# A change to a kernel

A Trainium2 kernel in Tile for eight cores. Each change is traced through the code before it is run; then its result is given, and at the end why.

## The inputs

From the reference program:

~~~python
kernel_name = 'mk_adj_resnorm_d1_adj_r2_c4870f'
_drawn_inputs = setup_float32
def setup_float32(seed: int=0):
    np.random.seed(seed)
    _w = jnp.asarray
    def _rec_inputs():
        import jax
        import jax.numpy as jnp
        _gk = jax.random.key(0)
        x = -0.001547 + 1.001 * jax.random.normal(jax.random.fold_in(_gk, 1), (1354, 64), jnp.float32)
        _w = (1.0 + jnp.arange(1354, dtype=jnp.float32)) ** (-0.5)
        _w = _w / _w.mean()
        _pij = jnp.clip(0.0118168 * _w[:, None] * _w[None, :], 0.0, 1.0)
        _a = jax.random.uniform(jax.random.fold_in(_gk, 2), (1354, 1354)) < _pij
        _a = jnp.logical_or(_a, jnp.eye(1354, dtype=bool))
        _af = _a.astype(jnp.float32)
        _af = _af * jax.random.uniform(jax.random.fold_in(_gk, 3), (1354, 1354), jnp.float32, 0.05, 1)
        adj = _af
        return (x, adj)
    x, adj = _rec_inputs()
    def _L0_gnn_setup():
        import jax, jax.numpy as jnp
        import numpy as np
        def _laplacian(A):
            d = jnp.sum(A, axis=-1)
            dinv = 1.0 / jnp.sqrt(d)
            return A * dinv[:, None] * dinv[None, :]
        def _poly(A, theta):
            t = jax.nn.sigmoid(theta)
            N = A.shape[-1]
            P = jnp.eye(N, dtype=A.dtype)
            seg = P
            for i in range(theta.shape[0]):
                seg = seg @ A
                P = P + seg * t[i]
            return P
        key = jax.random.key(0)
        k1, k2, k3, k4 = jax.random.split(key, 4)
        N, DIN, DOUT, K_CHEB = (2048, 64, 64, 2)
        return {'x': jax.random.normal(k1, (N, DIN), dtype=jnp.float32), 'A': jax.random.uniform(k2, (N, N), dtype=jnp.float32), 'theta': jax.random.normal(k3, (K_CHEB,), dtype=jnp.float32), 'W': jax.random.normal(k4, (DOUT, DIN), dtype=jnp.float32) / np.float32(np.sqrt(DIN)), 'b': jnp.zeros((DOUT,), dtype=jnp.float32), 'k': 4}
    _L0_gnn_all = _L0_gnn_setup()
    _L0_gnn_in = {k: v for k, v in _L0_gnn_all.items() if k in ('theta', 'W', 'b')}
    del _L0_gnn_all
    return {'x': x, 'adj': adj, 'L0_gnn_theta': _L0_gnn_in['theta'], 'L0_gnn_W': _L0_gnn_in['W'], 'L0_gnn_b': _L0_gnn_in['b']}
def setup_float32(seed=0):
    import zlib
    import numpy as np
    out = dict(_drawn_inputs(seed))
    spreads = {'L0_gnn_b': (0.0, 0.1)}
    factors = {'L0_gnn_theta': 64.0}
    for name, (base, spread) in spreads.items():
        noise = np.random.default_rng([zlib.crc32(name.encode()), seed]).standard_normal(out[name].shape)
        drawn = base * np.exp(spread * noise) if base else spread * noise
        out[name] = jnp.asarray(drawn.astype(out[name].dtype))
    for name, factor in factors.items():
        out[name] = (out[name] * factor).astype(out[name].dtype)
    return out
def setup_inputs():
    return {k: jnp.asarray(v).astype(jnp.bfloat16) for k, v in setup_float32(0).items()}
~~~

## The kernel

This version passes the check below.

~~~python
import numpy as np
import concourse.bass as bass
from concourse import mybir
BF = mybir.dt.bfloat16
F32 = mybir.dt.float32
ALU = mybir.AluOpType
ACTF = mybir.ActivationFunctionType
ET = mybir.EngineType
N = 1354
R = 176
NT = 11
NB = 11
HB = (80, 96)
HO = (0, 80)
CH = [(0, 256), (256, 512), (512, 768), (768, 1024), (1024, 1280), (1280, N)]
def input_shard_spec():
    return {}
def kernel(tc, ins, outs):
    nc = tc.nc
    x, A, theta, W, bias, out = (
        ins["x"], ins["adj"], ins["L0_gnn_theta"], ins["L0_gnn_W"], ins["L0_gnn_b"], outs[0],
    )
    G8 = [list(range(8))]
    sync = mybir.DependencyInfo(mybir.DependencyClass.Sync, mybir.DependencyReason.DATA)
    tab = np.zeros((8, 128, 16), np.float32)
    for r in range(8):
        for m in range(16):
            tab[r, 16 * r + m, m] = 1.0
    tabd = nc.inline_tensor(tab.reshape(1024, 16), name="rank_rows")
    pid = nc.sync.partition_id()
    apid = nc.scalar.partition_id()
    with tc.sbuf_pool(name="sb", bufs=1) as sb, tc.psum_pool(name="ps", bufs=2) as pp, tc.psum_pool(name="pT", bufs=1) as pT:
        def ps(shape, dt=F32):
            return pp.tile(shape, dt, tag="ps", name="ps")
        def st(shape, dt, name):
            return sb.tile(shape, dt, name=name)
        Aa = st([128, NT, N], BF, "Aa")
        own = st([96, 2, 8 * R], BF, "own")
        AT = st([128, NT, R], BF, "AT")
        L = st([128, NT, R], BF, "L")
        E = st([128, 16], F32, "E")
        junk = st([96, 2, N], BF, "junk")
        ident = st([128, 128], BF, "ident")
        idf = st([128, 128], F32, "idf")
        zz = st([128, 2 * R], BF, "zz")
        xj = st([128, 10, 64], BF, "xj")
        xl = st([74, 64], BF, "xl")
        xT = st([64, NB, 128], BF, "xT")
        xWf = st([128, NB, 64], F32, "xWf")
        xWm = st([128, NB], F32, "xWm")
        xW = st([128, NB, 64], BF, "xW")
        Wt = st([64, 64], BF, "Wt")
        WT = st([64, 64], BF, "WT")
        xo = st([96, 2, 64], BF, "xo")
        bb = st([96, 64], BF, "bb")
        xb = st([96, 2, 64], F32, "xb")
        xbm = st([96, 2], F32, "xbm")
        th = st([128, 2], BF, "th")
        tt = st([128, 2], F32, "tt")
        eps = st([96, 1], F32, "eps")
        warm = st([96, 1], F32, "warm")
        Gt = [st([128, 2, R], F32, f"G{i}") for i in range(6)]
        St = [st([128, 2, R], BF, f"S{i}") for i in range(6)]
        dk = st([128, NT], F32, "dk")
        sdk = st([128, NT], F32, "sdk")
        dinv = st([128, NT], F32, "dinv")
        lk = st([128, NT], F32, "lk")
        u0 = st([128, NT, 2], BF, "u0")
        yk = st([128, 2, NT], F32, "yk")
        wk = st([128, 2, NT], F32, "wk")
        drow = st([1, R], F32, "drow")
        ysb = st([2, R], F32, "ysb")
        wsb = st([2, R], F32, "wsb")
        wso = st([2, R], F32, "wso")
        res = st([96, 2, 64], BF, "res")
        every = st([88, 16, 64], BF, "every")
        dp = st([96, 2, 2], F32, "dp")
        dsum = st([96, 2], F32, "dsum")
        dio = st([96, 2], F32, "dio")
        wo = st([96, 2, 2], F32, "wo")
        co = st([96, 2], F32, "co")
        cj = st([128, NB], F32, "cj")
        e = st([128, NB], F32, "e")
        ic3 = st([128, NB, 3], BF, "ic3")
        icT = st([3, NB, 128], BF, "icT")
        t8 = st([96, 2, 8], F32, "t8")
        top = st([96, 2, 6, 8], F32, "top")
        with tc.collective(replica_groups=G8, shared_outs=[dk[:], yk[:], wk[:], every[:]], sems=5) as cc, \
                tc.manual_schedule(engines={ET.PE, ET.Activation, ET.DVE, ET.SP, ET.Pool}):
            s_d, s_y, s_w, s_o, s_p = cc.sems
            nc.vector.memset(eps[:], 1e-5)
            nc.scalar.dma_start(out=th[:], in_=theta[:].partition_broadcast(128))
            nc.scalar.activation(warm[:], eps[:], ACTF.Sigmoid)
            def own_rows(dst, src, eng1, r1):
                v = src[0:1280, :].rearrange("(b m) j -> b m j", m=128)
                ra = nc.s_assert_within(pid * 16 + 1280 - ((pid + 3) >> 3) * 48, 0, 1344,
                                        skip_runtime_bounds_check_because="16 * rank + 1280, 48 less from rank 5 on")
                rb = nc.s_assert_within(r1 * 16 + 1290 - ((r1 + 4) >> 3) * 64, 0, 1348,
                                        skip_runtime_bounds_check_because="16 * rank + 1290, 64 less from rank 4 on")
                nc.sync.dma_start(out=dst[0:80, 0], in_=v[0:5, bass.ds(pid * 16, 16), :])
                eng1.dma_start(out=dst[0:80, 1], in_=v[5:10, bass.ds(r1 * 16, 16), :])
                nc.sync.dma_start(out=dst[80:90, 1], in_=src[bass.ds(ra, 10), :])
                eng1.dma_start(out=dst[90:96, 1], in_=src[bass.ds(rb, 6), :])
            def load_chunk(i, after=None, part=None):
                c0, c1 = CH[i]
                d = []
                if part != 1:
                    d.append(nc.sync.dma_start(out=Aa[:, 0:10, c0:c1], in_=A[0:1280, c0:c1].rearrange("(t p) j -> p t j", p=128)))
                if part != 0:
                    d.append(nc.sync.dma_start(out=Aa[0:74, 10, c0:c1], in_=A[1280:N, c0:c1]))
                if after is not None:
                    tc.add_manual_dep(d[0].ins, after.ins.name, sync,
                                      reason="exchanges go ahead of the rows in the DMA queue")
            own_rows(own[:, :, 0:N], A, nc.scalar, apid)
            nc.sync.dma_start(out=xj[:], in_=x[0:1280, :].rearrange("(p b) f -> p b f", b=10))
            load_chunk(0)
            nc.sync.dma_start(out=E[:], in_=tabd[bass.ds(pid * 128, 128), :])
            nc.gpsimd.memset(ident[:], 0.0)
            nc.gpsimd.affine_select(out=ident[:], in_=ident[:], compare_op=ALU.not_equal, fill=1.0, base=0,
                                    pattern=[[-1, 128]], channel_multiplier=1)
            nc.vector.memset(zz[:], 0.0)
            nc.vector.memset(own[:, :, N:8 * R], 0.0)
            nc.vector.memset(dp[:], 0.5)
            nc.vector.memset(top[:], 0.0)
            nc.vector.memset(t8[:], 0.0)
            nc.vector.memset(wo[:], 0.5)
            nc.vector.tensor_copy(idf[:], ident[:])
            nc.scalar.activation(tt[:], th[:], ACTF.Sigmoid)
            scr = pT.tile([128, 2, R], F32, tag="T5", name="scr")
            Tb = [pT.tile([128, 2, R], F32, tag=f"T{i}", name="T") for i in range(4)]
            def t_zero(c):
                w = 2 if c < 5 else 1
                nc.tensor.matmul(Tb[c][:, 0:w, :], zz[:, 0:128], zz[:, 0:w * R], start=True, stop=False, skip_group_check=True)
            for c in range(4):
                t_zero(c)
            SPL = 830
            for h in range(2):
                m = HB[h]
                nc.vector.tensor_scalar(junk[0:m, h, 0:SPL], own[0:m, h, 0:SPL], 1.0, 0.0, ALU.mult, ALU.add,
                                        accum_out=dp[0:m, h, 0:1])
                nc.scalar.activation(junk[0:m, h, SPL:N], own[0:m, h, SPL:N], ACTF.Copy, accum_out=dp[0:m, h, 1:2])
            nc.vector.tensor_tensor(dsum[:], dp[:, :, 0], dp[:, :, 1], ALU.add)
            nc.scalar.activation(warm[:], eps[:], ACTF.Sqrt)
            def own_t(h, pa, ts):
                m = HB[h]
                for k, t in enumerate(ts):
                    nc.tensor.transpose(pa[:, k, 0:m], own[0:m, h, 128 * t:128 * t + 128], ident[0:m, 0:m])
            def spread(row):
                return row.rearrange("o (b s) -> o s b", s=16)
            def packed(row):
                return row.rearrange("o (s b) -> o s b", s=16)
            pa0 = ps([128, NT, 80], BF)
            own_t(0, pa0, range(11))
            t_zero(1)
            nc.tensor.matmul(Tb[1][:, 0, :], zz[:, 0:128], zz[:, 0:R], start=True, stop=False, skip_group_check=True)
            pa1 = ps([128, 10, 96], BF)
            for k in range(10):
                nc.tensor.transpose(pa1[:, k, :], own[0:96, 1, 128 * k:128 * k + 128], ident[0:96, 0:96])
                if k == 7:
                    pd = scr[0:1, 0, :]
                    for h in range(2):
                        nc.tensor.transpose(pd[:, HO[h]:HO[h] + HB[h]], dsum[0:HB[h], h:h + 1], idf[0:HB[h], 0:HB[h]])
            nc.vector.tensor_copy(AT[:, :, 0:80], pa0[:])
            dri = nc.vector.tensor_copy(packed(drow[:]), spread(pd[:]))
            inc = cc.remote_dma_broadcast_einops(dk[:], drow[:], remote_sem=s_d,
                                                 repeat="R o (a t) -> S (R a) (o t)", sizes={"t": NT, "a": 16})
            cc.wait_inc(s_d, inc, acquire=[dk[:]])
            load_chunk(1, dri)
            nc.sync.dma_start(out=xl[:], in_=x[1280:N, :])
            nc.sync.dma_start(out=Wt[:], in_=W[:, :])
            pa2 = ps([128, 1, 96], BF)
            own_t(1, pa2, [10])
            nc.vector.tensor_copy(AT[:, 0:10, 80:R], pa1[:])
            nc.vector.tensor_copy(AT[:, 10, 80:R], pa2[:, 0, :])
            xTv = xT[:, 0:10, :].rearrange("d b p -> d (b p)").rearrange("d (p b) -> d b p", b=10)
            pxs = [pT.tile([64, 6, 128], BF, tag="T4", name="px")]
            for b in range(6):
                nc.tensor.transpose(pxs[0][:, b, :], xj[:, b, :], ident[:])
            pxs.append(ps([64, 6, 128], BF))
            for b in range(6, 10):
                nc.tensor.transpose(pxs[1][:, b - 6, :], xj[:, b, :], ident[:])
            for i in range(3):
                t_zero(1)
            def t_init(c):
                w = 2 if c < 5 else 1
                n = 128 if c < 5 else 74
                nc.scalar.activation(Tb[c][0:n, 0:w, :], AT[0:n, 2 * c:2 * c + w, :], ACTF.Copy, scale=tt[0:n, 0:1])
            def t_diag(b):
                n = 128 if b < 10 else 74
                v = Tb[b // 2][0:n, b % 2, 16 * b:16 * b + 16]
                nc.vector.scalar_tensor_tensor(v, E[0:n], dk[0:n, b:b + 1], v, ALU.mult, ALU.add)
            nc.scalar.activation(sdk[:], dk[:], ACTF.Sqrt)
            t_init(0)
            nc.vector.reciprocal(lk[:], dk[:])
            nc.vector.reciprocal(dinv[:], sdk[:])
            nc.vector.tensor_scalar(lk[:], lk[:], tt[:, 1:2], None, ALU.mult)
            nc.vector.tensor_copy(u0[:, :, 0], dinv[:])
            nc.vector.tensor_scalar(L[:, 0, :], AT[:, 0, :], lk[:, 0:1], None, ALU.mult)
            nc.vector.tensor_tensor(u0[:, :, 1], dinv[:], u0[:, :, 0], ALU.subtract)
            for t in range(1, NT):
                if t == 4:
                    t_diag(0)
                    t_diag(1)
                if t % 4 == 2:
                    nc.scalar.activation(L[:, t, :], AT[:, t, :], ACTF.Copy, scale=lk[:, t:t + 1])
                else:
                    nc.vector.tensor_scalar(L[:, t, :], AT[:, t, :], lk[:, t:t + 1], None, ALU.mult)
            py = scr[0:2, 1, :]
            for t in range(NT):
                nc.tensor.matmul(py[:], u0[:, t, :], AT[:, t, :], start=(t == 0), stop=(t == NT - 1))
            yi = nc.scalar.copy(packed(ysb[:]), spread(py[:]))
            inc = cc.remote_dma_broadcast_einops(yk[:], ysb[:], remote_sem=s_y,
                                                 repeat="R o (a t) -> S (R a) o t", sizes={"t": NT, "a": 16})
            cc.wait_inc(s_y, inc, acquire=[yk[:]])
            load_chunk(2, yi)
            own_rows(xo, x, nc.sync, pid)
            nc.sync.dma_start(out=bb[:], in_=bias[:].partition_broadcast(96))
            t_init(1)
            t_init(2)
            nc.scalar.copy(xTv[:, 0:6], pxs[0][:])
            def block(b):
                c, o = b // 2, b % 2
                n = 128 if b < 10 else 74
                for t in range(NT):
                    k = 128 if t < 10 else 74
                    nc.tensor.matmul(Tb[c][0:n, o, :], Aa[0:k, t, 128 * b:128 * b + n], L[0:k, t, :],
                                     start=False, stop=(t == NT - 1), skip_group_check=True)
            block(0)
            block(1)
            ys = st([128, NT], F32, "ys")
            u = st([128, NT], F32, "u")
            u1 = st([128, NT, 2], BF, "u1")
            nc.vector.tensor_tensor(ys[:], yk[:, 0, :], yk[:, 1, :], ALU.add)
            nc.vector.tensor_tensor(ys[:], ys[:], lk[:], ALU.mult)
            nc.vector.scalar_tensor_tensor(u[:], dinv[:], tt[:, 0:1], ys[:], ALU.mult, ALU.add)
            nc.vector.tensor_copy(u1[:, :, 0], u[:])
            nc.vector.tensor_tensor(u1[:, :, 1], u[:], u1[:, :, 0], ALU.subtract)
            t_diag(2)
            t_diag(3)
            nc.tensor.transpose(pxs[1][:, 4, 0:74], xl[:], ident[0:74, 0:74])
            nc.scalar.copy(xTv[:, 6:10], pxs[1][:, 0:4])
            nc.scalar.copy(xT[:, 10, 0:74], pxs[1][:, 4, 0:74])
            pz = scr[0:2, 0, :]
            for t in range(NT):
                nc.tensor.matmul(pz[:], u1[:, t, :], AT[:, t, :], start=(t == 0), stop=(t == NT - 1))
            wi = nc.scalar.copy(packed(wsb[:]), spread(pz[:]))
            nc.vector.tensor_copy(wso[:], pz[:])
            inc = cc.remote_dma_broadcast_einops(wk[:], wsb[:], remote_sem=s_w,
                                                 repeat="R o (a t) -> S (R a) o t", sizes={"t": NT, "a": 16})
            cc.wait_inc(s_w, inc, acquire=[wk[:]])
            load_chunk(3, wi)
            load_chunk(4)
            load_chunk(5)
            pw = ps([64, 64], BF)
            nc.tensor.transpose(pw[:], Wt[:], ident[0:64, 0:64])
            nc.vector.tensor_copy(WT[:], pw[:])
            Tb.append(pT.tile([128, 2, R], F32, tag="T4", name="T"))
            t_zero(4)
            t_init(3)
            t_diag(4)
            t_diag(5)
            t_init(4)
            t_diag(6)
            t_diag(7)
            block(2)
            Tb.append(pT.tile([128, 2, R], F32, tag="T5", name="T"))
            t_zero(5)
            block(3)
            nc.vector.tensor_tensor(e[:], wk[:, 0, :], wk[:, 1, :], ALU.add)
            nc.vector.tensor_tensor(e[:], e[:], sdk[:], ALU.mult)
            nc.vector.tensor_tensor(e[:], e[:], dk[:], ALU.add)
            nc.scalar.activation(e[:], e[:], ACTF.Sqrt)
            nc.vector.reciprocal(cj[:], e[:])
            nc.vector.tensor_scalar(e[:], e[:], -0.5, None, ALU.mult)
            nc.vector.tensor_copy(ic3[:, :, 0], e[:])
            nc.vector.tensor_copy(ic3[:, :, 2], e[:])
            nc.vector.tensor_tensor(ic3[:, :, 1], e[:], ic3[:, :, 0], ALU.subtract)
            def xw(g):
                bs = range(0, 6) if g == 0 else range(6, NB)
                px = ps([128, 6, 64], F32)
                for b in bs:
                    n = 128 if b < 10 else 74
                    nc.tensor.matmul(px[0:n, b - bs[0], :], xT[:, b, 0:n], WT[:], start=True, stop=True,
                                     skip_group_check=True)
                if g == 0:
                    nc.scalar.copy(xWf[:, 0:6, :], px[:])
                else:
                    nc.scalar.copy(xWf[:, 6:10, :], px[:, 0:4])
                    nc.scalar.copy(xWf[0:74, 10, :], px[0:74, 4])
            def icvec(g):
                bs = range(0, 6) if g == 0 else range(6, NB)
                pi = ps([3, 6, 128], BF)
                for b in bs:
                    nc.tensor.transpose(pi[:, b - bs[0], :], ic3[:, b, :], ident[:])
                nc.scalar.copy(icT[:, bs[0]:bs[0] + len(bs), :], pi[:, 0:len(bs), :])
            def own_c():
                po = ps([96, 2, 2])
                for h in range(2):
                    nc.tensor.transpose(po[0:HB[h], h, :], wso[:, HO[h]:HO[h] + HB[h]], idf[0:2, 0:2])
                for h in range(2):
                    nc.vector.tensor_copy(wo[0:HB[h], h], po[0:HB[h], h])
                nc.scalar.activation(dio[:], dsum[:], ACTF.Sqrt)
                nc.vector.tensor_tensor(co[:], wo[:, :, 0], wo[:, :, 1], ALU.add)
                nc.vector.tensor_tensor(co[:], co[:], dio[:], ALU.mult)
                nc.vector.tensor_tensor(co[:], co[:], dsum[:], ALU.add)
                nc.scalar.activation(co[:], co[:], ACTF.Sqrt)
                nc.vector.reciprocal(co[:], co[:])
            def evac(c):
                for o in range(2):
                    b = 2 * c + o
                    if b >= NB:
                        continue
                    n = 128 if b < 10 else 74
                    nc.scalar.activation(Gt[c][0:n, o, :], Tb[c][0:n, o, :], ACTF.Copy, scale=cj[0:n, b:b + 1])
            def tmax(c):
                w = 256 if c < 5 else 82
                pn = ps([96, 2, 256])
                if c == 5:
                    for h in range(2):
                        nc.vector.max(pn[:, h, 74:82], top[:, h, 0:5].rearrange("p c e -> p (c e)"))
                for h in range(2):
                    for o in range(2):
                        b = 2 * c + o
                        if b >= NB:
                            continue
                        n = 128 if b < 10 else 74
                        nc.tensor.transpose(pn[0:HB[h], h, 128 * o:128 * o + n], Gt[c][0:n, o, HO[h]:HO[h] + HB[h]],
                                            idf[0:n, 0:n])
                for h in range(2):
                    nc.vector.max(top[0:HB[h], h, c, :] if c < 5 else t8[0:HB[h], h, :], pn[0:HB[h], h, 0:w])
            def centre():
                nc.vector.tensor_reduce(xWm[:, 0:10], xWf[:, 0:10], mybir.AxisListType.X, ALU.add)
                nc.vector.tensor_reduce(xWm[0:74, 10:11], xWf[0:74, 10:11], mybir.AxisListType.X, ALU.add)
                for n, b0, b1 in ((128, 0, 10), (74, 10, 11)):
                    v = xWm[0:n, b0:b1]
                    nc.gpsimd.tensor_scalar(v, v, 1.0 / 64, None, ALU.mult)
                    nc.gpsimd.tensor_tensor(xW[0:n, b0:b1], xWf[0:n, b0:b1],
                                            v.unsqueeze(2).to_broadcast([n, b1 - b0, 64]), ALU.subtract)
            def centre_own():
                for h in range(2):
                    m = HB[h]
                    nc.vector.tensor_tensor(xb[0:m, h], xo[0:m, h], bb[0:m], ALU.add)
                    nc.vector.tensor_reduce(xbm[0:m, h:h + 1], xb[0:m, h], mybir.AxisListType.X, ALU.add)
                    nc.gpsimd.tensor_scalar(xbm[0:m, h:h + 1], xbm[0:m, h:h + 1], 1.0 / 64, None, ALU.mult)
                    nc.gpsimd.tensor_tensor(xb[0:m, h], xb[0:m, h], xbm[0:m, h:h + 1].to_broadcast([m, 64]), ALU.subtract)
            evac(0)
            evac(1)
            t_diag(8)
            t_diag(9)
            block(4)
            tmax(0)
            block(5)
            t_init(5)
            evac(2)
            tmax(1)
            t_diag(10)
            xw(0)
            block(6)
            tmax(2)
            xw(1)
            own_c()
            centre()
            block(7)
            evac(3)
            icvec(0)
            centre_own()
            block(8)
            tmax(3)
            icvec(1)
            block(9)
            evac(4)
            tmax(4)
            block(10)
            evac(5)
            tmax(5)
            th3 = st([96, 2, 3], BF, "th3")
            thv = st([96, 2], F32, "thv")
            thT = st([3, R], BF, "thT")
            nc.vector.tensor_tensor(th3[:, :, 0:2], t8[:, :, 3:4].to_broadcast([96, 2, 2]), t8[:, :, 4:5].to_broadcast([96, 2, 2]),
                                    ALU.add)
            nc.vector.tensor_tensor(thv[:], t8[:, :, 3], t8[:, :, 4], ALU.add)
            nc.vector.tensor_tensor(th3[:, :, 2], thv[:], th3[:, :, 0], ALU.subtract)
            pt = ps([3, R], BF)
            for h in range(2):
                nc.tensor.transpose(pt[:, HO[h]:HO[h] + HB[h]], th3[0:HB[h], h, :], ident[0:HB[h], 0:HB[h]])
            nc.vector.tensor_copy(thT[:], pt[:])
            for b in range(NB):
                n = 128 if b < 10 else 74
                nc.tensor.matmul(Tb[b // 2][0:n, b % 2, :], icT[:, b, 0:n], thT[:], start=False, stop=True,
                                 skip_group_check=True)
            pr = ps([96, 2, 64])
            for c in range(6):
                n, w = (128, 2) if c < 5 else (74, 1)
                nc.vector.scalar_tensor_tensor(St[c][0:n, 0:w, :], Tb[c][0:n, 0:w, :], 0.0, Gt[c][0:n, 0:w, :],
                                               ALU.is_ge, ALU.mult)
            for b in range(NB):
                n = 128 if b < 10 else 74
                for h in (1, 0):
                    nc.tensor.matmul(pr[0:HB[h], h, :], St[b // 2][0:n, b % 2, HO[h]:HO[h] + HB[h]], xW[0:n, b, :],
                                     start=(b == 0 and h == 1), stop=(b == NB - 1), skip_group_check=True)
            o = st([96, 2, 64], F32, "o")
            sq = st([96, 2, 64], F32, "sq")
            vs = st([96, 2], F32, "vs")
            rs = st([96, 2], F32, "rs")
            for h in range(2):
                m = HB[h]
                nc.vector.scalar_tensor_tensor(o[0:m, h, :], pr[0:m, h, :], co[0:m, h:h + 1], xb[0:m, h, :], ALU.mult, ALU.add)
            nc.scalar.activation(sq[0:80, 0, :], o[0:80, 0, :], ACTF.Square, accum_out=vs[0:80, 0:1])
            nc.scalar.activation(rs[0:80, 0:1], vs[0:80, 0:1], ACTF.Sqrt, bias=eps[0:80], scale=1.0 / 64)
            nc.vector.scalar_tensor_tensor(sq[:, 1, :], o[:, 1, :], 1.0, o[:, 1, :], ALU.mult, ALU.mult, accum_out=vs[:, 1:2])
            nc.scalar.activation(rs[:, 1:2], vs[:, 1:2], ACTF.Sqrt, bias=eps[:], scale=1.0 / 64)
            incs = []
            for h in range(2):
                m = HB[h]
                nc.vector.reciprocal(rs[0:m, h:h + 1], rs[0:m, h:h + 1])
                nc.vector.tensor_scalar(res[0:m, h, :], o[0:m, h, :], rs[0:m, h:h + 1], None, ALU.mult)
                incs.append(cc.remote_dma_broadcast_einops(every[40 * h:40 * h + m // 2], res[0:m, h, :], remote_sem=(s_o, s_p)[h],
                                                           repeat="R (b s) f -> S (b R) s f", sizes={"s": 16, "b": m // 16}))
            ov = out[0:1344, :].rearrange("(p r) f -> p (r f)", r=16)
            ev = every[:].rearrange("p s f -> p (s f)")
            cc.wait_inc(s_o, incs[0], acquire=[every[0:40]])
            nc.sync.dma_start(out=ov[0:40], in_=ev[0:40])
            cc.wait_inc(s_p, incs[1], acquire=[every[40:88]])
            nc.scalar.dma_start(out=ov[40:84], in_=ev[40:84])
            nc.sync.dma_start(out=out[1344:N, :].rearrange("r f -> (r f)").unsqueeze(0), in_=ev[84:85, 0:640])
~~~

## The check

Each version is built for the chip and then run in the instruction-level simulator with its race detector on. The run must end, and the outputs must be finite and agree with the reference within bounds. A version can fail by a data race, a semaphore race, a deadlock, NaN or inf, wrong values, a read of memory that it has not written, or a refusal by the build. The simulator fills memory that was never written with NaN and refuses most reads of bytes that still belong to an earlier tile. Tile gives a tile its slot at its first write; tiles of one tag take their slots in the order in which the code first writes them, while other ready work may be reordered; a deadlock over slots is found when the kernel is built.

## Change 1, to the kernel above

~~~diff
--- before.py
+++ after.py
@@ -59,6 +59,9 @@
         tt = st([128, 2], F32, "tt")
         eps = st([96, 1], F32, "eps")
         warm = st([96, 1], F32, "warm")
+        sel = st([3, 128], BF, "sel")
+        thb = st([128, R], F32, "thb")
+        mk = st([128, 2, R], BF, "mk")
         Gt = [st([128, 2, R], F32, f"G{i}") for i in range(6)]
         St = [st([128, 2, R], BF, f"S{i}") for i in range(6)]
         dk = st([128, NT], F32, "dk")
@@ -118,6 +121,9 @@
             nc.gpsimd.memset(ident[:], 0.0)
             nc.gpsimd.affine_select(out=ident[:], in_=ident[:], compare_op=ALU.not_equal, fill=1.0, base=0,
                                     pattern=[[-1, 128]], channel_multiplier=1)
+            nc.gpsimd.memset(sel[:], 0.5)
+            nc.gpsimd.affine_select(out=sel[:], in_=sel[:], compare_op=ALU.not_equal, fill=0.0, base=-1,
+                                    pattern=[[0, 128]], channel_multiplier=1)
             nc.vector.memset(zz[:], 0.0)
             nc.vector.memset(own[:, :, N:8 * R], 0.0)
             nc.vector.memset(dp[:], 0.5)
@@ -151,8 +157,6 @@
                 return row.rearrange("o (s b) -> o s b", s=16)
             pa0 = ps([128, NT, 80], BF)
             own_t(0, pa0, range(11))
-            t_zero(1)
-            nc.tensor.matmul(Tb[1][:, 0, :], zz[:, 0:128], zz[:, 0:R], start=True, stop=False, skip_group_check=True)
             pa1 = ps([128, 10, 96], BF)
             for k in range(10):
                 nc.tensor.transpose(pa1[:, k, :], own[0:96, 1, 128 * k:128 * k + 128], ident[0:96, 0:96])
@@ -176,11 +180,13 @@
             pxs = [pT.tile([64, 6, 128], BF, tag="T4", name="px")]
             for b in range(6):
                 nc.tensor.transpose(pxs[0][:, b, :], xj[:, b, :], ident[:])
+            t_zero(1)
+            t_zero(1)
             pxs.append(ps([64, 6, 128], BF))
             for b in range(6, 10):
                 nc.tensor.transpose(pxs[1][:, b - 6, :], xj[:, b, :], ident[:])
-            for i in range(3):
-                t_zero(1)
+            t_zero(1)
+            t_zero(1)
             def t_init(c):
                 w = 2 if c < 5 else 1
                 n = 128 if c < 5 else 74
@@ -193,10 +199,11 @@
             t_init(0)
             nc.vector.reciprocal(lk[:], dk[:])
             nc.vector.reciprocal(dinv[:], sdk[:])
+            with nc.allow_low_precision(reason="high half of a two-term split; the low half is kept too"):
+                nc.vector.reciprocal(u0[:, :, 0], sdk[:])
             nc.vector.tensor_scalar(lk[:], lk[:], tt[:, 1:2], None, ALU.mult)
-            nc.vector.tensor_copy(u0[:, :, 0], dinv[:])
+            nc.vector.tensor_tensor(u0[:, :, 1], dinv[:], u0[:, :, 0], ALU.subtract)
             nc.vector.tensor_scalar(L[:, 0, :], AT[:, 0, :], lk[:, 0:1], None, ALU.mult)
-            nc.vector.tensor_tensor(u0[:, :, 1], dinv[:], u0[:, :, 0], ALU.subtract)
             for t in range(1, NT):
                 if t == 4:
                     t_diag(0)
@@ -205,6 +212,8 @@
                     nc.scalar.activation(L[:, t, :], AT[:, t, :], ACTF.Copy, scale=lk[:, t:t + 1])
                 else:
                     nc.vector.tensor_scalar(L[:, t, :], AT[:, t, :], lk[:, t:t + 1], None, ALU.mult)
+            dt0 = st([128, NT], F32, "dt0")
+            nc.vector.tensor_scalar(dt0[:], dinv[:], tt[:, 0:1], None, ALU.mult)
             py = scr[0:2, 1, :]
             for t in range(NT):
                 nc.tensor.matmul(py[:], u0[:, t, :], AT[:, t, :], start=(t == 0), stop=(t == NT - 1))
@@ -225,6 +234,19 @@
                     k = 128 if t < 10 else 74
                     nc.tensor.matmul(Tb[c][0:n, o, :], Aa[0:k, t, 128 * b:128 * b + n], L[0:k, t, :],
                                      start=False, stop=(t == NT - 1), skip_group_check=True)
+            def own_c_t():
+                po = ps([96, 2, 2])
+                for h in range(2):
+                    nc.tensor.transpose(po[0:HB[h], h, :], wso[:, HO[h]:HO[h] + HB[h]], idf[0:2, 0:2])
+                for h in range(2):
+                    nc.vector.tensor_copy(wo[0:HB[h], h], po[0:HB[h], h])
+            def own_c():
+                nc.scalar.activation(dio[:], dsum[:], ACTF.Sqrt)
+                nc.vector.tensor_tensor(co[:], wo[:, :, 0], wo[:, :, 1], ALU.add)
+                nc.vector.tensor_tensor(co[:], co[:], dio[:], ALU.mult)
+                nc.vector.tensor_tensor(co[:], co[:], dsum[:], ALU.add)
+                nc.scalar.activation(co[:], co[:], ACTF.Sqrt)
+                nc.vector.reciprocal(co[:], co[:])
             block(0)
             block(1)
             ys = st([128, NT], F32, "ys")
@@ -232,14 +254,15 @@
             u1 = st([128, NT, 2], BF, "u1")
             nc.vector.tensor_tensor(ys[:], yk[:, 0, :], yk[:, 1, :], ALU.add)
             nc.vector.tensor_tensor(ys[:], ys[:], lk[:], ALU.mult)
-            nc.vector.scalar_tensor_tensor(u[:], dinv[:], tt[:, 0:1], ys[:], ALU.mult, ALU.add)
-            nc.vector.tensor_copy(u1[:, :, 0], u[:])
+            nc.vector.tensor_tensor(u1[:, :, 0], ys[:], dt0[:], ALU.add)
+            nc.vector.tensor_tensor(u[:], ys[:], dt0[:], ALU.add)
             nc.vector.tensor_tensor(u1[:, :, 1], u[:], u1[:, :, 0], ALU.subtract)
             t_diag(2)
             t_diag(3)
             nc.tensor.transpose(pxs[1][:, 4, 0:74], xl[:], ident[0:74, 0:74])
             nc.scalar.copy(xTv[:, 6:10], pxs[1][:, 0:4])
             nc.scalar.copy(xT[:, 10, 0:74], pxs[1][:, 4, 0:74])
+            block(2)
             pz = scr[0:2, 0, :]
             for t in range(NT):
                 nc.tensor.matmul(pz[:], u1[:, t, :], AT[:, t, :], start=(t == 0), stop=(t == NT - 1))
@@ -256,13 +279,13 @@
             nc.vector.tensor_copy(WT[:], pw[:])
             Tb.append(pT.tile([128, 2, R], F32, tag="T4", name="T"))
             t_zero(4)
+            own_c_t()
             t_init(3)
             t_diag(4)
             t_diag(5)
             t_init(4)
             t_diag(6)
             t_diag(7)
-            block(2)
             Tb.append(pT.tile([128, 2, R], F32, tag="T5", name="T"))
             t_zero(5)
             block(3)
@@ -293,18 +316,6 @@
                 for b in bs:
                     nc.tensor.transpose(pi[:, b - bs[0], :], ic3[:, b, :], ident[:])
                 nc.scalar.copy(icT[:, bs[0]:bs[0] + len(bs), :], pi[:, 0:len(bs), :])
-            def own_c():
-                po = ps([96, 2, 2])
-                for h in range(2):
-                    nc.tensor.transpose(po[0:HB[h], h, :], wso[:, HO[h]:HO[h] + HB[h]], idf[0:2, 0:2])
-                for h in range(2):
-                    nc.vector.tensor_copy(wo[0:HB[h], h], po[0:HB[h], h])
-                nc.scalar.activation(dio[:], dsum[:], ACTF.Sqrt)
-                nc.vector.tensor_tensor(co[:], wo[:, :, 0], wo[:, :, 1], ALU.add)
-                nc.vector.tensor_tensor(co[:], co[:], dio[:], ALU.mult)
-                nc.vector.tensor_tensor(co[:], co[:], dsum[:], ALU.add)
-                nc.scalar.activation(co[:], co[:], ACTF.Sqrt)
-                nc.vector.reciprocal(co[:], co[:])
             def evac(c):
                 for o in range(2):
                     b = 2 * c + o
@@ -362,16 +373,17 @@
             centre()
             block(7)
             evac(3)
-            icvec(0)
             centre_own()
             block(8)
+            icvec(0)
+            block(9)
+            evac(4)
             tmax(3)
             icvec(1)
-            block(9)
-            evac(4)
             tmax(4)
             block(10)
             evac(5)
+            nc.scalar.activation(warm[:], eps[:], ACTF.Abs_reciprocal_sqrt)
             tmax(5)
             th3 = st([96, 2, 3], BF, "th3")
             thv = st([96, 2], F32, "thv")
@@ -384,20 +396,26 @@
             for h in range(2):
                 nc.tensor.transpose(pt[:, HO[h]:HO[h] + HB[h]], th3[0:HB[h], h, :], ident[0:HB[h], 0:HB[h]])
             nc.vector.tensor_copy(thT[:], pt[:])
-            for b in range(NB):
+            pb = ps([128, R])
+            nc.tensor.matmul(pb[:], sel[:], thT[:], start=True, stop=True, skip_group_check=True)
+            nc.scalar.copy(thb[:], pb[:])
+            nc.gpsimd.tensor_tensor(mk[:], Gt[0][:], thb[:].unsqueeze(1).to_broadcast([128, 2, R]), ALU.is_ge)
+            nc.gpsimd.tensor_tensor(St[0][:], mk[:], Gt[0][:], ALU.mult)
+            for b in range(2, NB):
                 n = 128 if b < 10 else 74
                 nc.tensor.matmul(Tb[b // 2][0:n, b % 2, :], icT[:, b, 0:n], thT[:], start=False, stop=True,
                                  skip_group_check=True)
             pr = ps([96, 2, 64])
-            for c in range(6):
+            for c in range(1, 6):
                 n, w = (128, 2) if c < 5 else (74, 1)
                 nc.vector.scalar_tensor_tensor(St[c][0:n, 0:w, :], Tb[c][0:n, 0:w, :], 0.0, Gt[c][0:n, 0:w, :],
                                                ALU.is_ge, ALU.mult)
-            for b in range(NB):
+            seq = [2, 3, 4, 5, 6, 7, 0, 1, 8, 9, 10]
+            for b in seq:
                 n = 128 if b < 10 else 74
                 for h in (1, 0):
                     nc.tensor.matmul(pr[0:HB[h], h, :], St[b // 2][0:n, b % 2, HO[h]:HO[h] + HB[h]], xW[0:n, b, :],
-                                     start=(b == 0 and h == 1), stop=(b == NB - 1), skip_group_check=True)
+                                     start=(b == seq[0] and h == 1), stop=(b == NB - 1), skip_group_check=True)
             o = st([96, 2, 64], F32, "o")
             sq = st([96, 2, 64], F32, "sq")
             vs = st([96, 2], F32, "vs")
@@ -406,13 +424,12 @@
                 m = HB[h]
                 nc.vector.scalar_tensor_tensor(o[0:m, h, :], pr[0:m, h, :], co[0:m, h:h + 1], xb[0:m, h, :], ALU.mult, ALU.add)
             nc.scalar.activation(sq[0:80, 0, :], o[0:80, 0, :], ACTF.Square, accum_out=vs[0:80, 0:1])
-            nc.scalar.activation(rs[0:80, 0:1], vs[0:80, 0:1], ACTF.Sqrt, bias=eps[0:80], scale=1.0 / 64)
+            nc.scalar.activation(rs[0:80, 0:1], vs[0:80, 0:1], ACTF.Abs_reciprocal_sqrt, bias=eps[0:80], scale=1.0 / 64)
             nc.vector.scalar_tensor_tensor(sq[:, 1, :], o[:, 1, :], 1.0, o[:, 1, :], ALU.mult, ALU.mult, accum_out=vs[:, 1:2])
-            nc.scalar.activation(rs[:, 1:2], vs[:, 1:2], ACTF.Sqrt, bias=eps[:], scale=1.0 / 64)
+            nc.scalar.activation(rs[:, 1:2], vs[:, 1:2], ACTF.Abs_reciprocal_sqrt, bias=eps[:], scale=1.0 / 64)
             incs = []
             for h in range(2):
                 m = HB[h]
-                nc.vector.reciprocal(rs[0:m, h:h + 1], rs[0:m, h:h + 1])
                 nc.vector.tensor_scalar(res[0:m, h, :], o[0:m, h, :], rs[0:m, h:h + 1], None, ALU.mult)
                 incs.append(cc.remote_dma_broadcast_einops(every[40 * h:40 * h + m // 2], res[0:m, h, :], remote_sem=(s_o, s_p)[h],
                                                            repeat="R (b s) f -> S (b R) s f", sizes={"s": 16, "b": m // 16}))
~~~

### Trace

1. The diff in order.
- New SBUF tiles `sel` [3,128] BF, `thb` [128,R] F32, `mk` [128,2,R] BF.
- Pool memset and `affine_select` build `sel`.
- Dummy zero matmuls into `Tb[1]` (tag T1) move and change in number.
- `u0[:, :, 0]` comes from a bf16 reciprocal; `dt0` [128,NT] is new; `u1` is formed from `ys + dt0`.
- `own_c` is split: `own_c_t` (a "ps" tile, `wo`) moves up to after `t_zero(4)`.
- `block(2)` moves ahead of the `pz` matmuls.
- `icvec(0)` and `tmax(3)` move later.
- A warm `Abs_reciprocal_sqrt` is added.
- `pb` (tag "ps"), `thb`, `mk` and Pool work give `St[0]`; threshold matmuls skip b = 0, 1; the final product uses `seq`.
- `Abs_reciprocal_sqrt` replaces Sqrt plus reciprocal for `rs`.

2. `sel`. Does the mask have the right rows? The `ident` line keeps the input where p - j is not 0 and fills where it is 0. With `base=-1`, `pattern=[[0, 128]]`, `channel_multiplier=1` the value is p - 1, so row 1 is filled with 0.0 and rows 0 and 2 keep 0.5. `thT` rows are high, high, low, because `th3[:, :, 0:2]` holds the bf16 sum twice and `th3[:, :, 2]` the remainder. The product is 0.5·high + 0.5·low, half the sum of the fourth and fifth maxima, on all 128 partitions. The operands are bf16 with K = 3, and the output is 176 fp32 = 704 bytes in one bank. The values hold.

3. Is the Pool test equivalent to the old one? The old one added `e = -0.5 * sqrt(...)` times the sum into `Tb` and tested for ≥ 0. `Gt = Tb * cj` and `cj` is the reciprocal of that square root, so Tb - 0.5·s/cj ≥ 0 is Gt ≥ 0.5·s, since cj is positive. `Gt[0]` is full on [128,2,176], as `evac(0)` writes both o with n = 128. The threshold lies midway between two neighbours, and its split keeps about 16 bits. The meaning is the same.

4. Operands on Pool. `mk`, `Gt[0]`, `thb` and `St[0]` are all SBUF tiles; PSUM `pb` goes through `nc.scalar.copy(thb[:], pb[:])` first. The Trainium skill says Pool cannot touch PSUM, and none of these operands does. The second Pool op reads `mk` at the partitions the same core wrote, and Tile tracks that dependency as well. Elementwise compare followed by multiply is plain tensor_tensor work; the Trainium skill does not list which compare ops Pool takes, so some refusal risk stays.

5. `Tb[1]` dummies. Could a `start=True` matmul destroy data? Writers: `t_zero(1)` in the loop over c, now four more after the `xj` transposes, then `t_init(1)` on ACT after `yi`. All the zeroings precede `t_init(1)` in the code and overlap it in bytes, so a WAW edge orders them. Every column's bit ends set, so later `start=False` matmuls accumulate onto ACT's values. The removed ones were also zeros only.

6. `block(2)` moved. It needs `Tb[1]` initialised, its diagonals, Aa columns 256..383, and `L`. `t_init(1)` stands after `load_chunk(2, yi)`; `t_diag(2)` and `t_diag(3)` stand above `block(2)`; columns come from `load_chunk(1, dri)`. On PE the order is now block(0), block(1), the `xl` transpose, block(2), pz. Does anything it waits for depend on `pz`? ACT's `t_init(1)` follows `yi`, which follows `py`; DVE's diagonals follow `yk`; chunk 1 depends only on `dri`. None depends on `pz` or `wi`, so no cycle. `block(3)` later adds to o = 1 of the same tile without a start. Closed.

7. `u0` and `u1`. The high half is bf16(1/sdk), inside `allow_low_precision`; the low half is `dinv` minus it, issued after both. `dinv` is still written for `dt0`. `dt0 = dinv * tt0` is written before the y exchange and read after. `u1` high is the rounded sum, `u` the full sum, and `u1` low their difference; same quantities as before. Padded `dk` entries come from rows that `own_rows` loads, so no zero enters the reciprocal.

8. `own_c_t`. `wso` is written by DVE's copy of `pz`, above. The tag "ps" now runs pxs[1], pw, po, pn0. `po` takes the slot of pxs[1], whose last readers are the ACT copies to `xT`, before `wi`. `pw` is released by the `WT` copy, which DVE issues before the `po` copies. `pn0` then takes pw's slot. `wo` rows 80..95 at h = 0 keep the 0.5 memset. `own_c()` still runs at its former call, after `wo`, and needs no tile of the tag.

9. Tail slots. Order: px1, pi0, pn3, pi1, pn4, pn5, pt, pb, pr. With two slots: pn3 waits for px1 (ACT copies to `xWf`), pi1 for pi0 (ACT copy), pn4 for pn3 (DVE max), pn5 for pi1, pt for pn4, pb for pn5, pr for pt (`thT` copy). Now ACT order: evac(3), pi0 copy, evac(4), pi1 copy, evac(5). evac(4) waits block(9), which PE issues before `tmax(3)` and `icvec(1)`; the pi0 transposes precede block(9). evac(5) waits block(10), which PE reaches after tmax(4), whose input evac(4) is earlier on ACT. pi1's copy also precedes evac(5). Every wait points backwards.

10. Could PE stall on `St[0]`? The chain is pb matmul, ACT copy, two Pool ops, then b = 0 and 1 in seventh and eighth place of `seq`. Pool waits only on ACT and ACT only on `pb`, which PE issued before the remaining threshold matmuls. No loop.

11. The start flag. `seq[0]` is 2, with h = 1 first: M = 96 clears quadrants 0–2 of the bank. The Trainium skill says `first_mm` clears bits over the whole bank on the written quadrants; h = 0 (M = 80, the same three quadrants, columns 0..63) then overwrites on its first matmul. Middle trip b = 7 then 0 accumulates; last b = 10 stops both. `seq` contains 0..10 once each. St[1..5] still come from `Tb` with threshold matmuls for b ≥ 2, and icT blocks 2..10 are written by both `icvec` calls.

12. `rs`. `Abs_reciprocal_sqrt` with scale 1/64 and bias eps gives 1/sqrt(var + 1e-5) on positive input, so the removed reciprocals are accounted for. Rows 0..79 at h = 0 and all 96 at h = 1 are written before their reads. The Trainium skill warns of Rsqrt and Reciprocal accuracy; it does not name this variant, and the result is only rounded to bf16.

13. Space grows by 256 + 704 + 704 + 44 bytes per partition, small.

14. Weighing. No race, slot cycle or unwritten read appears. The riskiest new access is PE's read of `St[0]` made by Pool, closed by the tracked write `nc.gpsimd.tensor_tensor(St[0][:], mk[:], Gt[0][:], ALU.mult)` ahead of the `seq` loop. What remains is builder acceptance of `is_ge` on Pool and of the new activation. The forecast is a pass.

Verdict before the run: it passes the check (chance of passing: 80 in 100).

### Result

The version was refused by the build.

~~~text
AssertionError: tensor_tensor on nc.gpsimd: is_ge with in0 dt.float32, in1 dt.float32 and out dt.bfloat16 has no Pool-engine datapath: with a floating-point out the Pool engine runs only pow, or add, subtract and mult on floating-point inputs (neuron-cc: NCC_IBIR766 "the Pool engine only supports pow/add/subtract/mult for float TensorTensor", or NCC_IXCG966 / NCC_IXCG083 when in0 is a 32- or 64-bit integer); use nc.vector.tensor_tensor
~~~

## Trying a fix

The build refuses a Pool `tensor_tensor` with op `is_ge`, in0 and in1 float32 and out bfloat16. Only the added line that writes `mk` matches: `Gt[0]` and `thb` are F32 tiles and `mk` is BF. With a floating-point output the Pool engine takes pow, or add, subtract and mult on floating-point inputs, so another float output dtype would not help. Step 4 treated the compare as plain work and left only a risk. The repair puts the compare on an engine that has it in `tensor_tensor`. The message names `nc.vector.tensor_tensor`, and all three operands can stay as they are. The next line, a mult of `mk` and `Gt[0]`, is within the Pool list and stays there; the other printed Pool `tensor_tensor` calls are subtracts. The shortcut without threshold matmuls for b = 0 and 1 is kept.

~~~diff
--- before.py
+++ after.py
@@ -400,5 +400,5 @@
             nc.tensor.matmul(pb[:], sel[:], thT[:], start=True, stop=True, skip_group_check=True)
             nc.scalar.copy(thb[:], pb[:])
-            nc.gpsimd.tensor_tensor(mk[:], Gt[0][:], thb[:].unsqueeze(1).to_broadcast([128, 2, R]), ALU.is_ge)
+            nc.vector.tensor_tensor(mk[:], Gt[0][:], thb[:].unsqueeze(1).to_broadcast([128, 2, R]), ALU.is_ge)
             nc.gpsimd.tensor_tensor(St[0][:], mk[:], Gt[0][:], ALU.mult)
             for b in range(2, NB):
~~~

The compare leaves Pool, and the remaining Pool mult has float inputs. VectorE now waits for ACT's copy of `pb`, whose matmul needs only `sel` and the earlier `thT` copy, so no cycle arises; `pr` still waits only for `pt`. Both compare inputs start at partition 0, and no tile is added. The refusal may have hidden another one, most likely over `Abs_reciprocal_sqrt`, or a numerical miss. A pass is more likely than not. Chance of passing: 85 in 100.

The patched version passed the check.

The run confirms that the build accepts the compare on VectorE and the mult on Pool, and that values and race checks hold; the patched version was not run on a chip. The patch cures the fault. It gives up the compare's place on Pool: VectorE now waits for `thb` before `St[1]` to `St[5]`. The forecast's "needs only `sel` and the earlier `thT` copy" leaves out that `pb` takes the slot of the last `tmax` tile. The maxima that free that slot come before the `thT` copy, so this adds no further wait.

## Why change 1 failed

The deciding rule is one of engine and operator, and it comes from the message: on Pool, a tensor_tensor with a floating-point output has a short list of operators, and comparisons are not in it. Before the change these lines were safe because the threshold test stood in `nc.vector.scalar_tensor_tensor`, on VectorE, and Pool's tensor_tensor calls were subtracts.

On a chip. The build refuses this version, so no program exists and nothing reaches a chip.

The trace in hindsight. Step 4 is where the trace went wrong. It tested the operands of the `mk` line for memory only, then called it "plain tensor_tensor work" and left the operator as "some refusal risk". The printed code gave a warning: every Pool tensor_tensor of the first kernel uses `ALU.subtract`, and its `ALU.is_ge` stands in `nc.vector.scalar_tensor_tensor`; Pool's only comparison is inside `affine_select`, another instruction. That pattern made the line new and doubtful, and the message then gave the exact rule. Step 14 did keep the acceptance of `is_ge` on Pool as an open point, but named PE's read of `St[0]`, written by the permitted mult, as the riskiest access and still forecast a pass. The patched version keeps that mult on Pool and passes.

Step 8's list of the "ps" tag holds: `pw` takes the slot of `pa2`, `po` that of `pxs[1]`, and the first `tmax` tile that of `pw`. Step 9 began its list at px1 and so did not draw pi0's wait for pn2; the waits it drew for the later tiles follow the two-slot order. Step 1 left out that `icvec(1)` moves later too, and step 5 put all four new `t_zero(1)` calls after the `xj` transposes, where two of them stand between the two groups of transposes; neither slip bears on the result.

To carry over. When a change puts an elementwise operation on Pool, check its operator together with the input and output dtypes as well as the memories: by this message, a Pool tensor_tensor with a floating-point output cannot do a comparison such as `is_ge`.
